# A change to a kernel

A Trainium2 kernel in Tile for eight cores. Each change is traced through the code before it is run; then its result is given, and at the end why.

## The inputs

From the reference program:

~~~python
kernel_name = 'mk_flamingo_gated_d1_seqx_r4_4faa87'
~~~

The reference program's inputs, by name, type and shape, before any split over the cores:

~~~text
x: bfloat16 [8, 512, 256]
ctx_1024: bfloat16 [8, 512, 256]
g_xattn: bfloat16 [1]
g_ffn: bfloat16 [1]
L0_xattn_wq: bfloat16 [256, 256]
L0_xattn_bq: bfloat16 [256]
L0_xattn_wk: bfloat16 [256, 256]
L0_xattn_bk: bfloat16 [256]
L0_xattn_wv: bfloat16 [256, 256]
L0_xattn_bv: bfloat16 [256]
L0_xattn_wo: bfloat16 [256, 256]
L0_xattn_bo: bfloat16 [256]
L0_xattn_pos_bias: bfloat16 [512, 512]
L0_xattn_gamma: bfloat16 [256]
L0_xattn_beta: bfloat16 [256]
L0_xattn_w1: bfloat16 [256, 1024]
L0_xattn_b1: bfloat16 [1024]
L0_xattn_w2: bfloat16 [1024, 256]
L0_xattn_b2: bfloat16 [256]
L0_ffn_W_r: bfloat16 [256, 256]
L0_ffn_W_k: bfloat16 [256, 256]
L0_ffn_W_v: bfloat16 [256, 256]
L0_ffn_mu_r: bfloat16 [256]
L0_ffn_mu_k: bfloat16 [256]
~~~

## The kernel

This version passes the check below. Lines that stand in the diff are not repeated here, as marked.

~~~python
from concourse import mybir
from concourse.libnrt import (
    PhysicalAddress,
    get_dma_mask_from_physical,
    logical_to_physical_core_id,
)
BF = mybir.dt.bfloat16
F32 = mybir.dt.float32
ALU = mybir.AluOpType
ACT = mybir.ActivationFunctionType
ET = mybir.EngineType
AX = mybir.AxisListType
P = 128
EPS = 1e-5
# ... lines 15 to 335 stand in the diff
~~~

## The check

Each version is built for the chip and then run in the instruction-level simulator with its race detector on. The run must end, and the outputs must be finite and agree with the reference within bounds. A version can fail by a data race, a semaphore race, a deadlock, NaN or inf, wrong values, a read of memory that it has not written, or a refusal by the build. The simulator fills memory that was never written with NaN and refuses most reads of bytes that still belong to an earlier tile. Tile gives a tile its slot at its first write; tiles of one tag take their slots in the order in which the code first writes them, while other ready work may be reordered; a deadlock over slots is found when the kernel is built.

## Change 1, to the kernel above

~~~diff
--- before.py
+++ after.py
@@ -15,321 +15,462 @@
 T = 512
 D = 256
 H = 1024
-S = 64
 NT = 4
+HT = 256
+LSC = 25
+LN2 = 0.6931471805599453
+ECLAMP = float(2.0 ** 30)
 def input_shard_spec():
     b = ("core_a", "core_b", "hbm")
     return {"x": (b, None, None), "ctx_1024": (b, None, None)}
 def kernel(tc, ins, outs):
     nc = tc.nc
-    out = outs[0]
-    pe, ve, sc, gp, sy = nc.tensor, nc.vector, nc.scalar, nc.gpsimd, nc.sync
     with (
         tc.sbuf_pool(name="const", bufs=1) as cp,
-        tc.sbuf_pool(name="work", bufs=1) as wp,
         tc.psum_pool(name="psum", bufs=8) as pp,
+        tc.manual_schedule(engines={ET.PE, ET.DVE, ET.Activation, ET.Pool, ET.SP}),
     ):
-        def ct(shape, dt, name):
-            return cp.tile(shape, dt, name=name)
-        def wt(shape, dt, name):
-            return wp.tile(shape, dt, name=name)
-        def ps(name, dt=F32):
-            return pp.tile([P, 512 if dt == F32 else 1024], dt, name=name, tag="ps")
-        sc.preload_act_table_set("natural_log_exp_and_others")
-        x_sb = ct([P, NT, D], BF, "x_sb")
-        c_sb = ct([P, NT, D], BF, "c_sb")
-        sy.dma_start(out=x_sb[:], in_=ins["x"][0].rearrange("(c p) d -> p c d", p=P))
-        sc.dma_start(out=c_sb[:], in_=ins["ctx_1024"][0].rearrange("(c p) d -> p c d", p=P))
-        def wload(name, eng, k, n):
-            t = ct([P, k, n], BF, "w_" + name)
-            eng.dma_start(out=t[:], in_=ins[name].rearrange("(k p) n -> p k n", p=P))
-            return t
-        wkv = ct([P, 2, 2 * D], BF, "wkv")
-        sy.dma_start(out=wkv[:, :, 0:D], in_=ins["L0_xattn_wk"].rearrange("(k p) n -> p k n", p=P))
-        sc.dma_start(out=wkv[:, :, D:2 * D], in_=ins["L0_xattn_wv"].rearrange("(k p) n -> p k n", p=P))
-        pos = wload("L0_xattn_pos_bias", gp, 4, T)
-        wq = wload("L0_xattn_wq", sy, 2, D)
-        vrow = ct([24, P], BF, "vrow")
-        vnames = [("L0_xattn_bq", 2), ("L0_xattn_gamma", 2), ("L0_xattn_beta", 2),
-                  ("L0_xattn_b1", 8), ("L0_ffn_mu_r", 2), ("L0_ffn_mu_k", 2)]
-        voff = {}
-        o = 0
-        for n, k in vnames:
-            voff[n] = o
-            gp.dma_start(out=vrow[o:o + k, :], in_=ins[n].rearrange("(k p) -> k p", p=P))
-            o += k
-        nv = o
-        rows = ct([1, 3, D], BF, "rows")
-        for i, n in enumerate(["L0_xattn_bv", "L0_xattn_bo", "L0_xattn_b2"]):
-            gp.dma_start(out=rows[:, i, :], in_=ins[n][None, :])
-        gb = ct([P, 2, D], BF, "gb")
-        gp.dma_start(out=gb[:, 0, :], in_=ins["L0_xattn_gamma"][None, :].to_broadcast([P, D]))
-        gp.dma_start(out=gb[:, 1, :], in_=ins["L0_xattn_beta"][None, :].to_broadcast([P, D]))
-        g_sb = ct([P, 2], BF, "g_sb")
-        gp.dma_start(out=g_sb[:, 0:1], in_=ins["g_xattn"][None, :].to_broadcast([P, 1]))
-        gp.dma_start(out=g_sb[:, 1:2], in_=ins["g_ffn"][None, :].to_broadcast([P, 1]))
-        wo = wload("L0_xattn_wo", sc, 2, D)
-        w1 = wload("L0_xattn_w1", sy, 2, H)
-        w2 = wload("L0_xattn_w2", sc, 8, D)
-        wr_n = wload("L0_ffn_W_r", sy, 2, D)
-        wk_n = wload("L0_ffn_W_k", sc, 2, D)
-        wv_n = wload("L0_ffn_W_v", sy, 2, D)
-        ones_f = ct([P, P], F32, "ones_f")
-        idf = ct([P, P], F32, "idf")
-        ve.memset(ones_f[:], 1.0)
-        gp.affine_select(out=idf[:], in_=ones_f[:], pattern=[[-1, P]], base=0, channel_multiplier=1,
-                         compare_op=ALU.is_equal, fill=0.0)
-        idb = ct([P, P], BF, "idb")
-        ve.tensor_copy(out=idb[:], in_=idf[:])
-        ones_r = ct([1, T], BF, "ones_r")
-        ve.memset(ones_r[:], 1.0)
-        eps_t = ct([P, 1], F32, "eps_t")
-        ve.memset(eps_t[:], EPS)
-        mhalf = ct([P, 1], F32, "mhalf")
-        ve.memset(mhalf[:], -0.5)
-        lnb = ct([P, 1], F32, "lnb")
-        LSC = 25
-        ve.memset(lnb[:], LSC * 0.6931471805599453)
-        tg = ct([P, 2], F32, "tg")
-        sc.activation(tg[:], g_sb[:], ACT.Exp, scale=2.0)
-        ve.tensor_scalar(out=tg[:], in0=tg[:], scalar1=1.0, scalar2=None, op0=ALU.add)
-        ve.reciprocal(out=tg[:], in_=tg[:])
-        ve.tensor_scalar(out=tg[:], in0=tg[:], scalar1=-2.0, scalar2=1.0, op0=ALU.mult, op1=ALU.add)
-        vps = ps("vps", BF)
-        pe.transpose(vps[:, 0:nv], vrow[0:nv, :], idb[0:nv, 0:nv])
-        vcol = ct([P, 24], F32, "vcol")
-        ve.tensor_copy(out=vcol[:, 0:nv], in_=vps[:, 0:nv])
-        def col(name, k):
-            return vcol[:, voff[name] + k:voff[name] + k + 1]
-        nbq = ct([P, 2], F32, "nbq")
-        ve.tensor_scalar(out=nbq[:], in0=vcol[:, voff["L0_xattn_bq"]:voff["L0_xattn_bq"] + 2],
-                         scalar1=-1.0, scalar2=None, op0=ALU.mult)
-        omu = ct([P, 4], F32, "omu")
-        ve.tensor_scalar(out=omu[:], in0=vcol[:, voff["L0_ffn_mu_r"]:voff["L0_ffn_mu_r"] + 4],
-                         scalar1=-1.0, scalar2=1.0, op0=ALU.mult, op1=ALU.add)
-        def rstd_pow(dst, var):
-            gp.tensor_scalar(out=dst, in0=var, scalar1=1.0, scalar2=EPS, op0=ALU.mult, op1=ALU.add)
-            gp.tensor_tensor(out=dst, in0=dst, in1=mhalf[:], op=ALU.pow)
-        st = wt([P, NT, 6], F32, "st")
-        mv = wt([P, NT, 2], F32, "mv")
-        rs = wt([P, NT], F32, "rs")
-        nmr = wt([P, NT], F32, "nmr")
-        emb = wt([P, NT, D], BF, "emb")
-        u = wt([P, NT, D], BF, "u_emb")
-        for c in range(NT):
+        emit(tc, nc, ins, outs[0], cp, pp)
+def emit(tc, nc, ins, out, cp, pp):
+    pe, ve, sc, gp, sy = nc.tensor, nc.vector, nc.scalar, nc.gpsimd, nc.sync
+    def sb(shape, dt, name):
+        return cp.tile(shape, dt, name=name)
+    def ps(name, dt=F32):
+        return pp.tile([P, 512 if dt == F32 else 1024], dt, name=name, tag="ps")
+    def mm(o, lhsT, rhs, start, stop):
+        pe.matmul(o, lhsT, rhs, start=start, stop=stop, skip_group_check=True)
+    x_sb = sb([P, NT, D], BF, "x_sb")
+    c_sb = sb([P, NT, D], BF, "c_sb")
+    xr = ins["x"][0].rearrange("(c p) d -> p c d", p=P)
+    cr = ins["ctx_1024"][0].rearrange("(c p) d -> p c d", p=P)
+    pos = ins["L0_xattn_pos_bias"]
+    wm = sb([P, NT, T], BF, "wm")
+    wkv = sb([P, 2, 2 * D], BF, "wkv")
+    def wload(name, eng, k, n):
+        t = sb([P, k, n], BF, "w_" + name)
+        eng.dma_start(out=t[:], in_=ins[name].rearrange("(k p) n -> p k n", p=P))
+        return t
+    roff = {}
+    rows = sb([1, 7 * D + H], BF, "rows")
+    r_o = [0]
+    def rload(name, n, eng=sy):
+        o = r_o[0]
+        r_o[0] += n
+        roff[name] = o
+        eng.dma_start(out=rows[:, o:o + n], in_=ins[name][None, :])
+    def row(name, a, b):
+        return rows[:, roff[name] + a:roff[name] + b]
+    pw = sb([P, NT, D], BF, "pw")
+    sy.dma_start(out=x_sb[:, 0:2, :], in_=xr[:, 0:2, :])
+    sc.dma_start(out=x_sb[:, 2:4, :], in_=xr[:, 2:4, :])
+    sy.dma_start(out=pw[:, 0, 64:256], in_=pos[0:128, 0:192])
+    for c in (1, 2):
+        (sy if c == 1 else sc).dma_start(out=pw[:, c, :], in_=pos[c * P:(c + 1) * P, c * P - 64:c * P + 192])
+    sy.dma_start(out=pw[:, 3, 0:192], in_=pos[384:512, 320:512])
+    sc.dma_start(out=c_sb[:], in_=cr)
+    sy.dma_start(out=wkv[:, :, 0:D], in_=ins["L0_xattn_wk"].rearrange("(k p) n -> p k n", p=P))
+    sy.dma_start(out=wkv[:, :, D:2 * D], in_=ins["L0_xattn_wv"].rearrange("(k p) n -> p k n", p=P))
+    wq = wload("L0_xattn_wq", sy, 2, D)
+    rload("L0_xattn_bq", D)
+    rload("L0_xattn_bv", D)
+    rload("L0_xattn_gamma", D)
+    rload("L0_xattn_beta", D)
+    rload("L0_xattn_b1", H)
+    wo = wload("L0_xattn_wo", sy, 2, D)
+    rload("L0_xattn_bo", D)
+    w1 = wload("L0_xattn_w1", sy, 2, H)
+    rows2 = sb([2, D], BF, "rows2")
+    sy.dma_start(out=rows2[0:1, :], in_=ins["L0_xattn_b2"][None, :])
+    sy.dma_start(out=rows2[1:2, :], in_=ins["L0_xattn_beta"][None, :])
+    rload("L0_ffn_mu_r", D)
+    rload("L0_ffn_mu_k", D)
+    g_sb = sb([P, 2], BF, "g_sb")
+    sy.dma_start(out=g_sb[:, 0:1], in_=ins["g_xattn"][None, :].to_broadcast([P, 1]))
+    sy.dma_start(out=g_sb[:, 1:2], in_=ins["g_ffn"][None, :].to_broadcast([P, 1]))
+    w2 = wload("L0_xattn_w2", sy, 8, D)
+    wr_n = wload("L0_ffn_W_r", sy, 2, D)
+    wk_n = wload("L0_ffn_W_k", sy, 2, D)
+    wv_n = wload("L0_ffn_W_v", sy, 2, D)
+    sc.preload_act_table_set("natural_log_exp_and_others")
+    onesb = sb([P, T], BF, "onesb")
+    ve.memset(onesb[:], 1.0)
+    ones_r = onesb[0:1, :]
+    idb = sb([P, P], BF, "idb")
+    gp.affine_select(out=idb[:], in_=onesb[:, 0:P], pattern=[[-1, P]], base=0, channel_multiplier=1,
+                     compare_op=ALU.is_equal, fill=0.0)
+    gp.memset(wm[:], 0.0)
+    eps_t = sb([P, 1], F32, "eps_t")
+    ve.memset(eps_t[:], EPS)
+    lnb = sb([P, 1], F32, "lnb")
+    ve.memset(lnb[:], LSC * LN2)
+    h2T = sb([P, 2, T + 1], BF, "h2T")
+    ve.memset(h2T[:, :, 0:1], 0.0)
+    wps = ps("warm")
+    for i in range(10):
+        mm(wps[:], onesb[:, 0:P], onesb[:], True, True)
+    st = sb([P, NT, 6], F32, "st")
+    mv = sb([P, NT, 2], F32, "mv")
+    rs = sb([P, NT], F32, "rs")
+    nmr = sb([P, NT], F32, "nmr")
+    u = sb([P, NT, D], BF, "u_emb")
+    embT = [sb([P, 2, HT], BF, f"embT{h}") for h in range(2)]
+    for h in range(2):
+        cs = (2 * h, 2 * h + 1)
+        for c in cs:
             ve.bn_stats(out=st[:, c, :], in_=x_sb[:, c, :])
+        for c in cs:
             ve.bn_aggr(out=mv[:, c, :], in_=st[:, c, :])
-        sc.activation(rs[:], mv[:, :, 1], ACT.Ln, bias=eps_t[:])
-        sc.activation(rs[:], rs[:], ACT.Exp, scale=-0.5)
-        ve.scalar_tensor_tensor(out=nmr[:], in0=mv[:, :, 0], scalar=-1.0, in1=rs[:], op0=ALU.mult, op1=ALU.mult)
-        for c in range(NT):
+        s2 = slice(2 * h, 2 * h + 2)
+        sc.activation(rs[:, s2], mv[:, s2, 1], ACT.Ln, bias=eps_t[:])
+        sc.activation(rs[:, s2], rs[:, s2], ACT.Exp, scale=-0.5)
+    for h in range(2):
+        cs = (2 * h, 2 * h + 1)
+        s2 = slice(2 * h, 2 * h + 2)
+        ve.scalar_tensor_tensor(out=nmr[:, s2], in0=mv[:, s2, 0], scalar=-1.0, in1=rs[:, s2], op0=ALU.mult, op1=ALU.mult)
+        for c in cs:
             ve.tensor_scalar(out=u[:, c, :], in0=x_sb[:, c, :], scalar1=rs[:, c:c + 1],
                              scalar2=nmr[:, c:c + 1], op0=ALU.mult, op1=ALU.add)
-            ve.tensor_tensor(out=emb[:, c, :], in0=u[:, c, :], in1=c_sb[:, c, :], op=ALU.add)
-        embT = wt([P, 2, T], BF, "embT")
-        for h in range(2):
-            tp = ps("tp_emb", BF)
-            for cc in range(2):
-                c = 2 * h + cc
-                for d in range(2):
-                    pe.transpose(tp[:, d * 256 + cc * P:d * 256 + cc * P + P], emb[:, c, d * P:(d + 1) * P], idb[:])
-            (sc.copy if h == 0 else ve.tensor_copy)(
-                embT[:, :, h * 256:(h + 1) * 256], tp[:, 0:512].rearrange("p (d t) -> p d t", d=2))
-        ew = wt([P, NT, T], BF, "ew")
-        wm = wt([P, NT, T], BF, "wm")
-        gp.affine_select(out=wm[:], in_=pos[:], pattern=[[P, NT], [-1, T]], base=S, channel_multiplier=1,
+    gp.affine_select(out=wm[:, 0, 0:192], in_=pw[:, 0, 64:256], pattern=[[-1, 192]], base=64, channel_multiplier=1,
+                     compare_op=ALU.is_gt, fill=0.0)
+    gp.affine_select(out=wm[:, 0, 0:192], in_=wm[:, 0, 0:192], pattern=[[1, 192]], base=64, channel_multiplier=-1,
+                     compare_op=ALU.is_gt, fill=0.0)
+    for c in (1, 2, 3):
+        n = 256 if c < 3 else 192
+        lo = c * P - 64
+        gp.affine_select(out=wm[:, c, lo:lo + n], in_=pw[:, c, 0:n], pattern=[[-1, n]], base=128, channel_multiplier=1,
                          compare_op=ALU.is_gt, fill=0.0)
-        gp.affine_select(out=wm[:], in_=wm[:], pattern=[[-P, NT], [1, T]], base=S, channel_multiplier=-1,
+        gp.affine_select(out=wm[:, c, lo:lo + n], in_=wm[:, c, lo:lo + n], pattern=[[1, n]], base=0, channel_multiplier=-1,
                          compare_op=ALU.is_gt, fill=0.0)
-        nmw = wt([P, NT], F32, "nmw")
-        ve.tensor_reduce(out=nmw[:], in_=wm[:], axis=AX.X, op=ALU.max, negate=True)
-        for c in range(NT):
-            sc.activation(ew[:, c, :], wm[:, c, :], ACT.Exp, bias=nmw[:, c:c + 1])
-        ewT = wt([P, NT, T], BF, "ewT")
-        for jc in range(NT):
-            tp = ps("tp_ew", BF)
+    nmw = sb([P, NT], F32, "nmw")
+    for c in range(NT):
+        lo, n = (0, 192) if c == 0 else ((c * P - 64), 256 if c < 3 else 192)
+        ve.tensor_reduce(out=nmw[:, c:c + 1], in_=wm[:, c, lo:lo + n], axis=AX.X, op=ALU.max, negate=True)
+    for h in range(2):
+        ep = ps(f"E{h}")
+        n = 0
+        for d in range(2):
+            for ci in range(2):
+                c = 2 * h + ci
+                o = ep[:, d * HT + ci * P:d * HT + (ci + 1) * P]
+                mm(o, c_sb[:, c, d * P:(d + 1) * P], idb[:], True, False)
+                mm(o, u[:, c, d * P:(d + 1) * P], idb[:], False, True)
+        sc.copy(embT[h][:], ep[:].rearrange("p (d t) -> p d t", d=2))
+    kmp = sb([P, 2, 2], F32, "kmp")
+    for h in range(2):
+        kp = ps(f"kT{h}")
+        for dc in range(2):
+            for k in range(2):
+                mm(kp[:, dc * HT:(dc + 1) * HT], wkv[:, k, dc * P:(dc + 1) * P], embT[h][:, k, :], k == 0, k == 1)
+        ve.tensor_reduce(out=kmp[:, h, :], in_=kp[:].rearrange("p (a t) -> p a t", a=2), axis=AX.X, op=ALU.max)
+    kmx = sb([P, 2], F32, "kmx")
+    ve.tensor_tensor(out=kmx[:], in0=kmp[:, 0, :], in1=kmp[:, 1, :], op=ALU.max)
+    dmx = sb([P, 2, P], BF, "dmx")
+    for dc in range(2):
+        ve.tensor_scalar(out=dmx[:, dc, :], in0=idb[:], scalar1=kmx[:, dc:dc + 1], scalar2=-1.0, op0=ALU.mult, op1=ALU.mult)
+    ew = sb([P, NT, T], BF, "ew")
+    for c in range(NT):
+        sc.activation(ew[:, c, :], wm[:, c, :], ACT.Exp, bias=nmw[:, c:c + 1])
+    eq = [sb([P, 2 * HT], F32, f"eq{h}") for h in range(2)]
+    qps = []
+    for h in range(2):
+        qp = ps(f"q{h}")
+        for dc in range(2):
+            o = qp[:, dc * HT:(dc + 1) * HT]
+            mm(o, row("L0_xattn_bq", dc * P, (dc + 1) * P), ones_r[:, 0:HT], True, False)
+            for k in range(2):
+                mm(o, wq[:, k, dc * P:(dc + 1) * P], embT[h][:, k, :], False, k == 1)
+        qps.append(qp)
+    ekv = sb([P, NT, 2 * D], BF, "ekv")
+    kvps = []
+    for c in range(NT):
+        kv = ps(f"kv{c}")
+        e = embT[c // 2]
+        cs = slice((c % 2) * P, (c % 2 + 1) * P)
+        for k in range(2):
+            mm(kv[:], e[:, k, cs], wkv[:, k, :], k == 0, False)
+        mm(kv[:, D:2 * D], ones_r[:, 0:P], row("L0_xattn_bv", 0, D), False, True)
+        kvps.append(kv)
+    for c in range(NT):
+        kv = kvps[c]
+        for dc in range(2):
+            mm(kv[:, dc * P:(dc + 1) * P], onesb[:, 0:P], dmx[:, dc, :], False, True)
+        sc.activation(ekv[:, c, 0:D], kv[:, 0:D], ACT.Exp)
+        ve.tensor_tensor(out=ekv[:, c, D:2 * D], in0=ekv[:, c, 0:D], in1=kv[:, D:2 * D], op=ALU.mult)
+    ewT = [sb([P, 2, T], BF, f"ewT{i}") for i in range(2)]
+    for i in range(2):
+        tp = ps(f"tp_ew{i}", BF)
+        for jj in range(2):
+            jc = 2 * i + jj
             for c in range(NT):
-                pe.transpose(tp[:, c * P:(c + 1) * P], ew[:, c, jc * P:(jc + 1) * P], idb[:])
-            (sc.copy if jc % 2 == 0 else ve.tensor_copy)(ewT[:, jc, :], tp[:, 0:T])
-        kmx = wt([P, 2], F32, "kmx")
-        for dc in range(2):
-            kp = ps("kT")
-            for k in range(2):
-                pe.matmul(kp[:], wkv[:, k, dc * P:(dc + 1) * P], embT[:, k, :], start=(k == 0), stop=(k == 1))
-            ve.tensor_reduce(out=kmx[:, dc:dc + 1], in_=kp[:], axis=AX.X, op=ALU.max, negate=True)
-        mrow = wt([1, 2 * D], BF, "mrow")
-        mps = ps("mps")
-        for dc in range(2):
-            pe.matmul(mps[0:1, dc * P:(dc + 1) * P], kmx[:, dc:dc + 1], idf[:], start=True, stop=True)
-        ve.tensor_copy(out=mrow[:, 0:D], in_=mps[0:1, 0:D])
-        ve.tensor_copy(out=mrow[:, D:2 * D], in_=rows[:, 0, :])
-        ekv = wt([P, NT, 2 * D], BF, "ekv")
-        for c in range(NT):
-            kvp = ps("kv")
-            for k in range(2):
-                pe.matmul(kvp[:], embT[:, k, c * P:(c + 1) * P], wkv[:, k, :], start=(k == 0), stop=False)
-            pe.matmul(kvp[:], ones_r[:, 0:P], mrow[:], start=False, stop=True)
-            sc.activation(ekv[:, c, 0:D], kvp[:, 0:D], ACT.Exp)
-            ve.tensor_tensor(out=ekv[:, c, D:2 * D], in0=ekv[:, c, 0:D], in1=kvp[:, D:2 * D], op=ALU.mult)
-        eq = wt([P, 2, T], F32, "eq")
-        for dc in range(2):
-            qp = ps("qT")
-            for k in range(2):
-                pe.matmul(qp[:], wq[:, k, dc * P:(dc + 1) * P], embT[:, k, :], start=(k == 0), stop=(k == 1))
-            sc.activation(eq[:, dc, :], qp[:], ACT.Exp, scale=-1.0, bias=nbq[:, dc:dc + 1])
-            gp.tensor_scalar(out=eq[:, dc, :], in0=eq[:, dc, :], scalar1=float(2.0 ** 30), scalar2=1.0,
-                             op0=ALU.min, op1=ALU.add)
-        yT = wt([P, 2, T], BF, "yT")
-        lm = wt([P, 2, T], F32, "lm")
-        for dc in range(2):
-            dp = ps("den")
-            for jc in range(NT):
-                pe.matmul(dp[:], ekv[:, jc, dc * P:(dc + 1) * P], ewT[:, jc, :], start=(jc == 0), stop=(jc == 3))
-            ve.tensor_tensor(out=lm[:, dc, :], in0=eq[:, dc, :], in1=dp[:], op=ALU.mult)
-            sc.activation(lm[:, dc, :], lm[:, dc, :], ACT.Ln, scale=float(2.0 ** LSC))
-            sc.activation(lm[:, dc, :], lm[:, dc, :], ACT.Exp, scale=-1.0, bias=lnb[:])
-            np_ = ps("num")
-            for jc in range(NT):
-                pe.matmul(np_[:], ekv[:, jc, D + dc * P:D + (dc + 1) * P], ewT[:, jc, :], start=(jc == 0), stop=(jc == 3))
-            ve.tensor_tensor(out=yT[:, dc, :], in0=lm[:, dc, :], in1=np_[:], op=ALU.mult)
-        wrT = ct([P, 2, 2, D], BF, "wrT")
-        wkT = ct([P, 2, 2, D], BF, "wkT")
-        wvT = ct([P, 2, D], BF, "wvT")
-        for wi, (wn, dst) in enumerate([(wr_n, wrT), (wk_n, wkT), (wv_n, wvT)]):
-            tp = ps("tp_w", BF)
-            for cc in range(2):
-                for dd in range(2):
-                    pe.transpose(tp[:, cc * D + dd * P:cc * D + (dd + 1) * P], wn[:, dd, cc * P:(cc + 1) * P], idb[:])
-            for cc in range(2):
-                src = tp[:, cc * D:(cc + 1) * D]
-                if wi == 2:
-                    ve.tensor_scalar(out=dst[:, cc, :], in0=src, scalar1=tg[:, 1:2], scalar2=None, op0=ALU.mult)
+                pe.transpose(tp[:, jj * T + c * P:jj * T + (c + 1) * P], ew[:, c, jc * P:(jc + 1) * P], idb[:])
+        if i == 0:
+            sc.copy(ewT[i][:], tp[:].rearrange("p (a t) -> p a t", a=2))
+        else:
+            ve.tensor_copy(out=ewT[i][:], in_=tp[:].rearrange("p (a t) -> p a t", a=2))
+    for h in range(2):
+        sc.activation(eq[h][:], qps[h][:], ACT.Exp, scale=-1.0)
+        gp.tensor_scalar(out=eq[h][:], in0=eq[h][:], scalar1=ECLAMP, scalar2=0.0, op0=ALU.min, op1=ALU.max)
+    yT = [sb([P, 2, HT], BF, f"yT{h}") for h in range(2)]
+    lm = [sb([P, 2 * HT], F32, f"lm{h}") for h in range(2)]
+    dens, nums = [], []
+    for h in range(2):
+        for kind, lst in (("den", dens), ("num", nums)):
+            t = ps(f"{kind}{h}")
+            off = 0 if kind == "den" else D
+            for dc in range(2):
+                for jc in range(NT):
+                    mm(t[:, dc * HT:(dc + 1) * HT], ekv[:, jc, off + dc * P:off + (dc + 1) * P],
+                       ewT[jc // 2][:, jc % 2, h * HT:(h + 1) * HT], jc == 0, jc == 3)
+            lst.append(t)
+    def aft(h):
+        ve.scalar_tensor_tensor(out=lm[h][:], in0=eq[h][:], scalar=1.0, in1=dens[h][:], op0=ALU.add, op1=ALU.mult)
+        sc.activation(lm[h][:], lm[h][:], ACT.Ln, scale=float(2.0 ** LSC))
+        sc.activation(lm[h][:], lm[h][:], ACT.Exp, scale=-1.0, bias=lnb[:])
+        ve.tensor_tensor(out=yT[h][:].rearrange("p a t -> p (a t)"), in0=lm[h][:], in1=nums[h][:], op=ALU.mult)
+    vps = ps("vps")
+    n = 0
+    for nm in ("L0_xattn_gamma", "L0_xattn_beta", "L0_ffn_mu_r", "L0_ffn_mu_k"):
+        for k in range(2):
+            mm(vps[:, n:n + 1], row(nm, k * P, (k + 1) * P), ones_r[:, 0:1], True, True)
+            n += 1
+    vcol = sb([P, 8], F32, "vcol")
+    ve.tensor_copy(out=vcol[:], in_=vps[:, 0:8])
+    bcol = sb([P, 2], BF, "bcol")
+    ve.tensor_copy(out=bcol[:], in_=vps[:, 2:4])
+    omu = sb([P, 4], F32, "omu")
+    ve.tensor_scalar(out=omu[:], in0=vcol[:, 4:8], scalar1=-1.0, scalar2=1.0, op0=ALU.mult, op1=ALU.add)
+    tg = sb([P, 2], F32, "tg")
+    sc.activation(tg[:], g_sb[:], ACT.Exp, scale=2.0)
+    ve.tensor_scalar(out=tg[:], in0=tg[:], scalar1=1.0, scalar2=None, op0=ALU.add)
+    ve.reciprocal(out=tg[:], in_=tg[:])
+    ve.tensor_scalar(out=tg[:], in0=tg[:], scalar1=-2.0, scalar2=1.0, op0=ALU.mult, op1=ALU.add)
+    aft(0)
+    w1g = sb([P, 2, H], BF, "w1g")
+    dgm = sb([P, 2, P], BF, "dgm")
+    for k in range(2):
+        gp.tensor_scalar(out=w1g[:, k, :], in0=w1[:, k, :], scalar1=vcol[:, k:k + 1], scalar2=1.0, op0=ALU.mult, op1=ALU.mult)
+        gp.tensor_scalar(out=dgm[:, k, :], in0=idb[:], scalar1=vcol[:, k:k + 1], scalar2=1.0, op0=ALU.mult, op1=ALU.mult)
+    b1p = ps("b1p")
+    for hh in range(8):
+        o = b1p[:, hh:hh + 1]
+        mm(o, row("L0_xattn_b1", hh * P, (hh + 1) * P), ones_r[:, 0:1], True, False)
+        for k in range(2):
+            mm(o, w1[:, k, hh * P:(hh + 1) * P], bcol[:, k:k + 1], False, k == 1)
+    b1c = sb([P, 8], F32, "b1c")
+    ve.tensor_copy(out=b1c[:], in_=b1p[:, 0:8])
+    gbp = ps("gbp")
+    mm(gbp[:, 0:D], ones_r[:, 0:P], row("L0_xattn_gamma", 0, D), True, True)
+    mm(gbp[:, D:2 * D], ones_r[:, 0:P], row("L0_xattn_beta", 0, D), True, True)
+    gbt = sb([P, 2 * D], F32, "gbt")
+    ve.tensor_scalar(out=gbt[:], in0=gbp[:], scalar1=tg[:, 0:1], scalar2=None, op0=ALU.mult)
+    gam = gbt[:, 0:D]
+    aft(1)
+    xp = sb([P, NT, D], F32, "xp")
+    for c in range(NT):
+        gp.tensor_tensor(out=xp[:, c, :], in0=gbt[:, D:2 * D], in1=x_sb[:, c, :], op=ALU.add)
+    ahT = [sb([P, 2, HT], BF, f"ahT{h}") for h in range(2)]
+    hT = [sb([P, 8, HT], BF, f"hT{h}") for h in range(2)]
+    x1 = [sb([P, D], F32, f"x1_{c}") for c in range(NT)]
+    ob = [sb([P, D], BF, f"ob{c}") for c in range(NT)]
+    sm = {}
+    def stats(src, nm):
+        s6 = sb([P, 6], F32, nm + "_s6")
+        m2 = sb([P, 2], F32, nm + "_m2")
+        r = sb([P, 1], F32, nm + "_r")
+        ve.bn_stats(out=s6[:], in_=src)
+        ve.bn_aggr(out=m2[:], in_=s6[:])
+        sc.activation(r[:], m2[:, 1:2], ACT.Ln, bias=eps_t[:])
+        sc.activation(r[:], r[:], ACT.Exp, scale=-0.5)
+        sm[nm] = (m2[:, 0:1], r[:])
+    zs = {}
+    def z_mm(c):
+        zp = ps(f"z{c}")
+        h, cs = c // 2, slice((c % 2) * P, (c % 2 + 1) * P)
+        mm(zp[:, 0:D], ones_r[:, 0:P], row("L0_xattn_bo", 0, D), True, False)
+        for d in range(2):
+            mm(zp[:, d * P:(d + 1) * P], embT[h][:, d, cs], idb[:], False, False)
+        for d in range(2):
+            mm(zp[:, 0:D], yT[h][:, d, cs], wo[:, d, :], False, d == 1)
+        zs[c] = zp
+    ahs = {}
+    def z_norm(c):
+        mu, r = sm[f"n1_{c}"]
+        ah = sb([P, D], BF, f"ah{c}")
+        ve.tensor_scalar(out=ah[:], in0=zs[c][:, 0:D], scalar1=mu, scalar2=r, op0=ALU.subtract, op1=ALU.mult)
+        ahs[c] = ah
+    def z_tr(h):
+        tp = ps(f"tp_a{h}", BF)
+        for ci in range(2):
+            for d in range(2):
+                pe.transpose(tp[:, d * HT + ci * P:d * HT + (ci + 1) * P], ahs[2 * h + ci][:, d * P:(d + 1) * P], idb[:])
+        sc.copy(ahT[h][:], tp[:, 0:2 * HT].rearrange("p (d t) -> p d t", d=2))
+    def ff1(h):
+        for j in range(4):
+            hp = ps(f"h{h}_{j}")
+            for jj in range(2):
+                hh = 2 * j + jj
+                for k in range(2):
+                    mm(hp[:, jj * HT:(jj + 1) * HT], w1g[:, k, hh * P:(hh + 1) * P], ahT[h][:, k, :], k == 0, k == 1)
+            for jj in range(2):
+                hh = 2 * j + jj
+                src = hp[:, jj * HT:(jj + 1) * HT]
+                if j % 2 == 0:
+                    sc.activation(hT[h][:, hh, :], src, ACT.Relu, bias=b1c[:, hh:hh + 1])
                 else:
-                    mu = voff["L0_ffn_mu_r"] + 2 * wi + cc
-                    ve.tensor_scalar(out=dst[:, cc, 0, :], in0=src, scalar1=vcol[:, mu:mu + 1], scalar2=None, op0=ALU.mult)
-                    ve.tensor_scalar(out=dst[:, cc, 1, :], in0=src, scalar1=omu[:, 2 * wi + cc:2 * wi + cc + 1],
-                                     scalar2=None, op0=ALU.mult)
-        gam = ct([P, D], F32, "gam")
-        ve.tensor_scalar(out=gam[:], in0=gb[:, 0, :], scalar1=tg[:, 0:1], scalar2=None, op0=ALU.mult)
-        btg = ct([P, D], F32, "btg")
-        ve.tensor_scalar(out=btg[:], in0=gb[:, 1, :], scalar1=tg[:, 0:1], scalar2=None, op0=ALU.mult)
-        xp = ct([P, NT, D], F32, "xp")
-        for c in range(NT):
-            gp.tensor_tensor(out=xp[:, c, :], in0=btg[:], in1=x_sb[:, c, :], op=ALU.add)
-        sc.preload_act_table_set("sigmoid_and_others")
-        aT = wt([P, 2, T], BF, "aT")
-        hT = wt([P, 8, T], BF, "hT")
-        h2T = wt([P, 2, T + 1], BF, "h2T")
-        ve.memset(h2T[:, :, 0:1], 0.0)
-        x1 = wt([P, NT, D], F32, "x1")
-        ob = wt([P, NT, D], BF, "ob")
-        def ln_stats(src, nm):
-            s6 = wt([P, 6], F32, nm + "_s6")
-            m2 = wt([P, 2], F32, nm + "_m2")
-            r = wt([P, 1], F32, nm + "_r")
-            ve.bn_stats(out=s6[:], in_=src)
-            ve.bn_aggr(out=m2[:], in_=s6[:])
-            rstd_pow(r[:], m2[:, 1:2])
-            return m2[:, 0:1], r[:]
-        for c in range(NT):
-            ts = slice(c * P, (c + 1) * P)
-            zp = ps("z")
-            pe.matmul(zp[:, 0:D], ones_r[:, 0:P], rows[:, 1, :], start=True, stop=False)
-            for d in range(2):
-                pe.matmul(zp[:, d * P:(d + 1) * P], embT[:, d, ts], idb[:], start=False, stop=False, skip_group_check=True)
-            pe.matmul(zp[:, 0:D], yT[:, 0, ts], wo[:, 0, :], start=False, stop=False)
-            pe.matmul(zp[:, 0:D], yT[:, 1, ts], wo[:, 1, :], start=False, stop=True)
-            mu, r = ln_stats(zp[:, 0:D], f"ln1_{c}")
-            ah = wt([P, D], BF, f"ah{c}")
-            ve.tensor_scalar(out=ah[:], in0=zp[:, 0:D], scalar1=mu, scalar2=r, op0=ALU.subtract, op1=ALU.mult)
-            tp = ps("tp_a", BF)
-            for d in range(2):
-                pe.transpose(tp[:, d * P:(d + 1) * P], ah[:, d * P:(d + 1) * P], idb[:])
-            for d in range(2):
-                sc.activation(aT[:, d, ts], tp[:, d * P:(d + 1) * P], ACT.Identity,
-                              scale=col("L0_xattn_gamma", d), bias=col("L0_xattn_beta", d))
-        for half in range(2):
-            hs = slice(half * 256, (half + 1) * 256)
-            for j in range(4):
-                hp = ps("h")
-                for jj in range(2):
-                    hh = 2 * j + jj
-                    for k in range(2):
-                        pe.matmul(hp[:, jj * 256:(jj + 1) * 256], w1[:, k, hh * P:(hh + 1) * P], aT[:, k, hs],
-                                  start=(k == 0), stop=(k == 1), skip_group_check=True)
-                for jj in range(2):
-                    hh = 2 * j + jj
-                    if jj == 0:
-                        sc.activation(hT[:, hh, hs], hp[:, jj * 256:(jj + 1) * 256], ACT.Relu, bias=col("L0_xattn_b1", hh))
-                    else:
-                        ve.tensor_scalar(out=hT[:, hh, hs], in0=hp[:, jj * 256:(jj + 1) * 256], scalar1=col("L0_xattn_b1", hh),
-                                         scalar2=0.0, op0=ALU.add, op1=ALU.max)
-        for c in range(NT):
-            ts = slice(c * P, (c + 1) * P)
-            zp = ps("z2")
-            pe.matmul(zp[:, 0:D], ones_r[:, 0:P], rows[:, 2, :], start=True, stop=False)
-            for d in range(2):
-                pe.matmul(zp[:, d * P:(d + 1) * P], aT[:, d, ts], idb[:], start=False, stop=False, skip_group_check=True)
-            for hh in range(8):
-                pe.matmul(zp[:, 0:D], hT[:, hh, ts], w2[:, hh, :], start=False, stop=(hh == 7))
-            mu, r = ln_stats(zp[:, 0:D], f"ln2_{c}")
-            yv = wt([P, D], F32, f"yv{c}")
-            ve.scalar_tensor_tensor(out=yv[:], in0=zp[:, 0:D], scalar=mu, in1=gam[:], op0=ALU.subtract, op1=ALU.mult)
-            ve.scalar_tensor_tensor(out=x1[:, c, :], in0=yv[:], scalar=r, in1=xp[:, c, :], op0=ALU.mult, op1=ALU.add)
-            mu, r = ln_stats(x1[:, c, :], f"ln3_{c}")
-            hh2 = wt([P, D], BF, f"hh2{c}")
-            ve.tensor_scalar(out=hh2[:], in0=x1[:, c, :], scalar1=mu, scalar2=r, op0=ALU.subtract, op1=ALU.mult)
-            tp = ps("tp_h2", BF)
-            for d in range(2):
-                pe.transpose(tp[:, d * P:(d + 1) * P], hh2[:, d * P:(d + 1) * P], idb[:])
-            sc.copy(h2T[:, :, 1 + c * P:1 + (c + 1) * P], tp[:, 0:256].rearrange("p (d t) -> p d t", d=2))
-            rp = ps("r")
+                    ve.tensor_scalar(out=hT[h][:, hh, :], in0=src, scalar1=b1c[:, hh:hh + 1], scalar2=0.0,
+                                     op0=ALU.add, op1=ALU.max)
+    wrT = sb([P, 2, 2, D], BF, "wrT")
+    wkT = sb([P, 2, 2, D], BF, "wkT")
+    wvT = sb([P, 2 * D], BF, "wvT")
+    def prep_w(wi):
+        wn = (wr_n, wk_n, wv_n)[wi]
+        tp = ps(f"tp_w{wi}", BF)
+        for cc in range(2):
+            for dd in range(2):
+                pe.transpose(tp[:, cc * D + dd * P:cc * D + (dd + 1) * P], wn[:, dd, cc * P:(cc + 1) * P], idb[:])
+        if wi == 2:
+            ve.tensor_scalar(out=wvT[:], in0=tp[:, 0:2 * D], scalar1=tg[:, 1:2], scalar2=None, op0=ALU.mult)
+            return
+        pl = sb([P, 2, D], BF, f"wpl{wi}")
+        sc.copy(pl[:].rearrange("p a d -> p (a d)"), tp[:, 0:2 * D])
+        dst = (wrT, wkT)[wi]
+        for cc in range(2):
+            i = 2 * wi + cc
+            gp.tensor_scalar(out=dst[:, cc, 0, :], in0=pl[:, cc, :], scalar1=vcol[:, 4 + i:5 + i], scalar2=1.0,
+                             op0=ALU.mult, op1=ALU.mult)
+            gp.tensor_scalar(out=dst[:, cc, 1, :], in0=pl[:, cc, :], scalar1=omu[:, i:i + 1], scalar2=1.0,
+                             op0=ALU.mult, op1=ALU.mult)
+    prep_w(0)
+    z_mm(0)
+    z_mm(1)
+    stats(zs[0][:, 0:D], "n1_0")
+    stats(zs[1][:, 0:D], "n1_1")
+    z_norm(0)
+    z_norm(1)
+    prep_w(1)
+    z_tr(0)
+    z_mm(2)
+    z_mm(3)
+    stats(zs[2][:, 0:D], "n1_2")
+    stats(zs[3][:, 0:D], "n1_3")
+    ff1(0)
+    z_norm(2)
+    z_norm(3)
+    z_tr(1)
+    prep_w(2)
+    t_ = {}
+    def s_a(c):
+        zp = ps(f"z2_{c}")
+        h, cs = c // 2, slice((c % 2) * P, (c % 2 + 1) * P)
+        mm(zp[:, 0:D], onesb[0:2, 0:P], rows2[:], True, False)
+        for d in range(2):
+            mm(zp[:, d * P:(d + 1) * P], ahT[h][:, d, cs], dgm[:, d, :], False, False)
+        for hh in range(8):
+            mm(zp[:, 0:D], hT[h][:, hh, cs], w2[:, hh, :], False, hh == 7)
+        stats(zp[:, 0:D], f"n2_{c}")
+        t_["z2", c] = zp
+    def s_b(c):
+        yv = sb([P, D], F32, f"yv{c}")
+        ve.scalar_tensor_tensor(out=yv[:], in0=t_["z2", c][:, 0:D], scalar=sm[f"n2_{c}"][0], in1=gam,
+                                op0=ALU.subtract, op1=ALU.mult)
+        t_["yv", c] = yv
+    def s_c(c):
+        ve.scalar_tensor_tensor(out=x1[c][:], in0=t_["yv", c][:], scalar=sm[f"n2_{c}"][1], in1=xp[:, c, :],
+                                op0=ALU.mult, op1=ALU.add)
+        stats(x1[c][:], f"n3_{c}")
+    def s_d(c):
+        mu, r = sm[f"n3_{c}"]
+        hh2 = sb([P, D], BF, f"hh2{c}")
+        ve.tensor_scalar(out=hh2[:], in0=x1[c][:], scalar1=mu, scalar2=r, op0=ALU.subtract, op1=ALU.mult)
+        tp = ps(f"tp_h{c}", BF)
+        for d in range(2):
+            pe.transpose(tp[:, d * P:(d + 1) * P], hh2[:, d * P:(d + 1) * P], idb[:])
+        sc.copy(h2T[:, :, 1 + c * P:1 + (c + 1) * P], tp[:, 0:2 * P].rearrange("p (d t) -> p d t", d=2))
+    def s_e(c):
+        kp = ps(f"k2_{c}")
+        for dd in range(2):
             n = 0
-            for s in range(2):
+            for s in (1, 0):
                 for k in range(2):
                     sl = slice(1 - s + c * P, 1 - s + (c + 1) * P)
-                    pe.matmul(rp[:, 0:D], h2T[:, k, sl], wrT[:, k, s, :], start=(n == 0), stop=(n == 3))
+                    mm(kp[:, dd * P:(dd + 1) * P], wkT[:, k, s, dd * P:(dd + 1) * P], h2T[:, k, sl], n == 0, n == 3)
                     n += 1
-            rsig = wt([P, D], F32, f"rsig{c}")
-            sc.activation(rsig[:], rp[:, 0:D], ACT.Sigmoid)
-            kp = ps("k2")
-            for dd in range(2):
-                n = 0
-                for s in range(2):
-                    for k in range(2):
-                        sl = slice(1 - s + c * P, 1 - s + (c + 1) * P)
-                        pe.matmul(kp[:, dd * P:(dd + 1) * P], wkT[:, k, s, dd * P:(dd + 1) * P], h2T[:, k, sl],
-                                  start=(n == 0), stop=(n == 3), skip_group_check=True)
-                        n += 1
-            ka = wt([P, D], F32, f"ka{c}")
-            sc.activation(ka[:], kp[:, 0:D], ACT.Relu)
-            kaT = wt([P, D], BF, f"kaT{c}")
-            ve.tensor_tensor(out=kaT[:], in0=ka[:], in1=ka[:], op=ALU.mult)
-            vp = ps("v2")
+        rp = ps(f"r_{c}")
+        n = 0
+        for s in (1, 0):
             for k in range(2):
-                pe.matmul(vp[:, 0:D], kaT[:, k * P:(k + 1) * P], wvT[:, k, :], start=(k == 0), stop=(k == 1))
-            fo = wt([P, D], F32, f"fo{c}")
-            ve.tensor_tensor(out=fo[:], in0=rsig[:], in1=vp[:, 0:D], op=ALU.mult)
-            ve.tensor_tensor(out=ob[:, c, :], in0=fo[:], in1=x1[:, c, :], op=ALU.add)
-        recv = wt([P, 8, NT, D], BF, "recv")
-        with tc.collective(replica_groups=[list(range(8))], shared_outs=[recv[:]], sems=1) as cc:
-            (sem,) = cc.sems
-            for arm in tc.SwitchCoreId([ET.Pool, ET.SP, ET.Activation], n=256):
+                sl = slice(1 - s + c * P, 1 - s + (c + 1) * P)
+                mm(rp[:, 0:D], h2T[:, k, sl], wrT[:, k, s, :], n == 0, n == 3)
+                n += 1
+        ka = sb([P, D], BF, f"ka{c}")
+        sc.activation(ka[:], kp[:, 0:D], ACT.Relu)
+        er = sb([P, D], F32, f"er{c}")
+        sc.activation(er[:], rp[:, 0:D], ACT.Exp, scale=-1.0)
+        gp.tensor_scalar(out=er[:], in0=er[:], scalar1=ECLAMP, scalar2=0.0, op0=ALU.min, op1=ALU.max)
+        t_["ka", c], t_["er", c] = ka, er
+    def s_f(c):
+        ka, er = t_["ka", c], t_["er", c]
+        kaT = sb([P, D], BF, f"kaT{c}")
+        ve.tensor_tensor(out=kaT[:], in0=ka[:], in1=ka[:], op=ALU.mult)
+        vp = ps(f"v2_{c}")
+        for k in range(2):
+            mm(vp[:, 0:D], kaT[:, k * P:(k + 1) * P], wvT[:, k * D:(k + 1) * D], k == 0, k == 1)
+        sc.activation(er[:], er[:], ACT.Ln, bias=1.0)
+        sc.activation(er[:], er[:], ACT.Exp, scale=-1.0)
+        t_["v", c] = vp
+    def s_g(c):
+        fo = sb([P, D], F32, f"fo{c}")
+        ve.tensor_tensor(out=fo[:], in0=t_["er", c][:], in1=t_["v", c][:, 0:D], op=ALU.mult)
+        ve.tensor_tensor(out=ob[c][:], in0=fo[:], in1=x1[c][:], op=ALU.add)
+    recv = [sb([P, 7, D], BF, f"recv{c}") for c in range(NT)]
+    with tc.collective(replica_groups=[list(range(8))], shared_outs=[r[:] for r in recv], sems=NT) as cc:
+        def send(c):
+            rows_c = slice(c * P, (c + 1) * P)
+            for arm in tc.SwitchCoreId([ET.Pool, ET.SP], n=256):
                 rank = arm.logical % 8
                 if rank == 0:
-                    sy.dma_start(out=out[0].rearrange("(c p) d -> p c d", p=P), in_=ob[:])
-                    n = 0
-                    for r in range(1, 8):
-                        lg = arm.logical + r
-                        n += 16 if r < 4 else 8
-                    cc.wait_entry_barrier(synchronizes=[recv[:]])
-                    cc.wait_inc(sem, n, acquire=[recv[:]])
-                    for r in range(1, 8):
-                        (sy if r % 2 else sc).dma_start(out=out[r].rearrange("(c p) d -> p c d", p=P), in_=recv[:, r, :, :])
+                    sy.dma_start(out=out[0, rows_c, :], in_=ob[c][:])
+                    if c == 0:
+                        cc.wait_entry_barrier(synchronizes=[r[:] for r in recv])
+                    cc.wait_inc(cc.sems[c], 3 * 16 + 4 * 8, acquire=[recv[c][:]])
+                    sy.dma_start(out=out[1:8, rows_c, :].rearrange("r p d -> p r d"), in_=recv[c][:])
                 else:
                     dst = logical_to_physical_core_id(arm.logical - rank, arm.node_id_4 & 1, trn_type="TRN2")
                     pa = PhysicalAddress.from_phys(dst)
                     mask = get_dma_mask_from_physical(int(arm) % 128, dst)
                     assert bin(mask).count("1") == (16 if rank < 4 else 8)
-                    cc.remote_dma(recv[:, rank, :, :], ob[:], remote_sem=sem, pid=pa.pnc, routing_id=pa.rid,
-                                  dma_engine_mask=mask)
+                    cc.remote_dma(recv[c][:, rank - 1, :], ob[c][:], remote_sem=cc.sems[c], pid=pa.pnc,
+                                  routing_id=pa.rid, dma_engine_mask=mask)
+        s_a(0)
+        s_b(0)
+        s_a(1)
+        s_c(0)
+        s_b(1)
+        ff1(1)
+        s_d(0)
+        s_c(1)
+        s_e(0)
+        s_a(2)
+        s_d(1)
+        s_f(0)
+        s_b(2)
+        s_e(1)
+        s_c(2)
+        s_g(0)
+        send(0)
+        s_a(3)
+        s_f(1)
+        s_b(3)
+        s_d(2)
+        s_g(1)
+        send(1)
+        s_c(3)
+        s_e(2)
+        s_d(3)
+        s_f(2)
+        s_e(3)
+        s_g(2)
+        send(2)
+        s_f(3)
+        s_g(3)
+        send(3)
~~~

### Trace

1. Hunks in order.
 - Constants: `S` goes; `HT`, `LSC`, `LN2`, `ECLAMP` come.
 - Body: `tc.manual_schedule` over five engines, and all SBUF tiles in `cp` with bufs=1. PSUM keeps tag "ps" with 8 bufs.
 - Loads: windowed `pw`, a flat `rows` [1, 7D+H], `rows2`.
 - Attention: embedding, k, q, den and num per half, kv per chunk. `dmx` replaces `mrow`.
 - FFN: `w1g`, `b1c`, `dgm` fold gamma and beta.
 - Tail: stages `s_a`..`s_g`; four `recv` tiles and four semaphores.

2. Row offsets. `rload` runs for bq, bv, gamma, beta, b1, bo, mu_r, mu_k. That is seven D plus one H, 1792+1024 = 2816, equal to the width. b2 and beta go to `rows2` partitions 0 and 1. Every `row(name, ...)` names a loaded row.

3. Does the windowed mask match? For c=0, `base=64, channel_multiplier=1`, pattern -1 keeps 64+p-j>0, and the second select keeps 64-p+j>0. For c=1, lo=64, j=64+jj and i=128+p, so i-j = p+64-jj. The tests 128+p-jj>0 and jj-p>0 are again |i-j|<64. For c=3, lo=320 and n=192 ends at 512. `pw[:, 0, 0:64]` and `pw[:, 3, 192:256]` are never loaded, and no select reads them: c=0 reads 64:256, c=3 reads 0:192. Outside the windows `gp.memset(wm[:], 0.0)` supplies the zeros, before the selects on Pool. The maximum over a window equals the row maximum, because each window holds an out-of-band zero (row 127 has columns 0..63).

4. PSUM accumulation bits. The Trainium skill's PSUM page says a start clears the bits of the whole bank on the written quadrants, so an interleaved start would lose partial sums. In `E0`, each 128-column region gets its start and its accumulate before the next start. The same holds for kT, q, den (dc outer, jc inner), b1p, h and k2. In kv, the start is the full 512 columns at k=0. The bias add and the later `mm(kv[:, dc * P:(dc + 1) * P], onesb[:, 0:P], dmx[:, dc, :], False, True)` have no start, and nothing else starts in that bank between them, since kv0..kv3 hold four different slots. The bits remain set, so the late add accumulates. z and z2 have a single start over 0:D.

5. Is the shift value right? `onesb[:, 0:P]` transposed times diag(-kmax) sums each column over partitions and gives -kmax[n] on every token row. `kmx` is the un-negated maximum and `scalar2=-1.0` turns it. The bv half lands in D:2D.

6. Sigmoid and division. q includes bq, then Exp with scale -1, a clamp to 2^30, and `(eq + 1) * den` in one `scalar_tensor_tensor`. Ln and Exp with `lnb` give the reciprocal. The later `er` path is Ln(er+1) and Exp(-x), a sigmoid. Ln, Exp and Relu all sit in the preloaded set or are filler in every set. `bias=1.0` is an immediate; the Trainium skill allows immediate scale and bias.

7. FFN folding. relu(w1ᵀ(γ·ah+β)+b1) becomes `w1g` with `b1c` = b1 + w1ᵀβ; `bcol` takes `vps[:, 2:4]`, the beta columns in the order gamma, beta, mu_r, mu_k. The residual is `dgm` times ah plus beta, with beta in `rows2` through `onesb[0:2, 0:P]`. `omu` uses columns 4:8 and index 2wi+cc, matching `vcol[:, 4 + i:5 + i]`. The terms agree.

8. Could manual order deadlock on the eight slots? Number the ps tiles in first-write order: warm 1, E 2-3, kT 4-5, q 6-7, kv 8-11, tp_ew 12-13, den0 14, num0 15, den1 16, num1 17, vps 18, b1p 19, gbp 20, tp_w0 21, z0 22, z1 23, tp_w1 24, tp_a0 25, z2 26, z3 27, h0 28-31, tp_a1 32, tp_w2 33, z2_0 34.
 Take a tile to reuse the slot eight back. den0 needs q0, whose reader `eq[0]` stands earlier. z0 needs den0, read in `aft(0)`; tp_w1 needs den1, read in `aft(1)`; h0_2 needs z0, read by `z_norm(0)`; all are earlier. Tile 34 needs z2, read by `z_norm(2)` before `s_a(0)`.
 Continuing: z2_1 35, h1 36-39, tp_h0 40, k2_0 41, r_0 42 (needs z2_0, `s_b(0)` done), z2_2 43 (needs z2_1, `s_b(1)` before `ff1(1)`), tp_h1 44, v2_0 45, k2_1 46, r_1 47, z2_3 48, v2_1 49, tp_h2 50, k2_2 51 (needs z2_2, `s_b(2)`), r_2 52, tp_h3 53 (needs v2_0, `s_g(0)`), v2_2 54, k2_3 55, r_3 56 (needs z2_3, `s_b(3)`), v2_3 57 (needs v2_1, `s_g(1)`). Every releasing read precedes its reuser in the text, so waits only point backwards and no cycle forms.

9. Token shift. `s_e(0)` with s=1 reads `h2T` columns 0..127; column 0 comes from the memset. `s_e(1)` reads 128..255, where 128 is token 127 from `s_d(0)`. `s_e(3)` follows `s_d(3)` and `s_d(2)`. No column is read unwritten.

10. Operand legality. GpSimd touches `eq`, `w1`, `idb`, `gbt`, `pl`, `er` and others: all SBUF. VectorE two-input operations take at most one PSUM input each: eq with dens, lm with nums, z2 with gam, er with v, ekv with kv. Transposes go to bf16 tiles of 1024 elements, exactly one bank, and `tp_ew` fills it; even unit runs satisfy the transpose rule. Does any bank have ACT and DVE reading together? In `ff1` a bank belongs to one engine by `j % 2`; kv's DVE read needs ACT's `ekv`. The E and ewT copies are sole readers.

11. Space. The largest tiles are `recv` 14336 bytes, hT 8192, rows 5632; the remainder are about 4 KiB or less, for a sum of roughly 150 KiB. That is far below 208 KiB.

12. Communication. Each semaphore c gets three increments of 16 and four of 8, so 80, equal to `3 * 16 + 4 * 8`. Slot `rank - 1` runs 0..6 and is read back as `out[1:8, rows_c, :]`. One semaphore per chunk keeps waits from being met by another chunk's increments. Can the entry barrier at c==0 serve later chunks? It lists every `recv` tile, and those have no earlier user. Each `ob[c]` is written in `s_g(c)` before `send(c)`. On Pool, `send(0)` waits for `s_g(0)`, whose `er` clamp was issued earlier on Pool, in `s_e(0)`; `send(1)` likewise follows `s_e(1)`. On rank 0, SP blocks on peers, but no later compute needs SP. The internals of the barrier are not shown.

13. Weighing. No traced place fails. The riskiest new access is the late start-free add into kv, closed by `mm(kv[:], e[:, k, cs], wkv[:, k, :], k == 0, False)` having set the bits with no later start in that bank. Residual risk lies in the compute interleaved with four switch blocks inside the collective, and in the added bf16 roundings. The forecast is a pass.

Verdict before the run: it passes the check (chance of passing: 77 in 100).

### Result

The version produced NaN or inf.

~~~text
concourse.bass_interp.WorkerFailure: Worker process crashed during simulation: 1 (exit code 1)
Worker 1 raised bass_rust.NonfiniteError: dt.float32@r_0_686_set:[[512, 128], [1, 256]]_acted has 124 nonfinite elements, 0.37841796875%
~~~

## Trying a fix

The message says that worker 1 crashed on a nonfinite activation result for `r_0`: 124 of 128 x 256 = 32768 elements, 0.378 percent. The only activation that reads `rp` is `sc.activation(er[:], rp[:, 0:D], ACT.Exp, scale=-1.0)` in `s_e(0)`. An fp32 exponential overflows once `-r` passes about 88.7. The scattered count fits that. The `ECLAMP` minimum on Pool stands after the Exp and comes too late. The change set this off by replacing `ACT.Sigmoid`, which saturates. The repair has to bound the exponent before Exp. `rp` lies in PSUM, so VectorE must do it, not Pool. The Exp of q is unguarded too, but the passing version takes it of the same q.

~~~diff
--- before.py
+++ after.py
@@ -406,5 +406,6 @@
         sc.activation(ka[:], kp[:, 0:D], ACT.Relu)
         er = sb([P, D], F32, f"er{c}")
-        sc.activation(er[:], rp[:, 0:D], ACT.Exp, scale=-1.0)
+        ve.tensor_scalar(out=er[:], in0=rp[:, 0:D], scalar1=-30.0 * LN2, scalar2=None, op0=ALU.max)
+        sc.activation(er[:], er[:], ACT.Exp, scale=-1.0)
         gp.tensor_scalar(out=er[:], in0=er[:], scalar1=ECLAMP, scalar2=0.0, op0=ALU.min, op1=ALU.max)
         t_["ka", c], t_["er", c] = ka, er
~~~

With r held at or above `-30.0 * LN2`, Exp gives at most about 2^30, the bound that `ECLAMP` already sets, so the sigmoid is unchanged beyond about 1e-9. No tile is added. VectorE gains one read of `rp`, which ScalarE no longer touches, and it waits only for work earlier in the text, so no cycle arises. What remains is what the crash hid: the bf16 `ka`, the interleaved sends and their orderings, none of them yet run to the end. Chance of passing: 77 in 100.

The patched version passed the check.

The run confirms that the overflow was the fault of the failing version; the patched version was not run on a chip. The patch bounds the exponent with one more VectorE instruction per chunk, so the inf never arises. It only satisfies the check: the `ECLAMP` minimum already turned that inf into 2^30, so the sigmoid that follows stays essentially the same. "so VectorE must do it" is false: ScalarE also reads PSUM and could bound `rp`. The Pool clamp on `er` is now nearly redundant. The Exp into `eq` has the same unguarded form and could be bounded likewise.

## Why change 1 failed

The rule that decides the case comes from the message: an activation result must itself be finite, whatever the next instruction does with it.

In the earlier passing kernel r went through `ACT.Sigmoid`, which exposes no exponential. There `eq` also had Exp before a min, and likely its inputs were small enough.

On a chip, only the checker objects: min with 2^30 turns inf into 2^30, and the sigmoid becomes about 1e-9 (not run).

The trace in hindsight. Step 6 went wrong. It wrote "Exp with scale -1, a clamp to 2^30" for q and called the `er` path "a sigmoid", checking algebra and table sets but never the range before the clamp. It assumed that a later min makes an earlier Exp safe. The removed `ACT.Sigmoid` shows that r had no exposed exponential before, and `ECLAMP` itself shows that large values were expected. How large r gets is not printed, but the risk was visible, and the check lists "NaN or inf" among the ways in which a version fails.

Step 13 therefore ranked the kv add and bf16 rounding above the real risk. The patched version passed with both in place.

Step 12 is right that SP blocks on peers on rank 0, but it does not say what blocks it: `cc.wait_inc` only declares a count, and it is the DMA on SP reading `recv[c]` that waits for it.

Step 11's sum of 150 KiB is too high: the printed SBUF tiles add up to about 130 KiB per partition, and its 14336 bytes for `recv` and 8192 for `hT` are totals over four and two tiles. Its conclusion, that this is below 208 KiB, holds.

Recounted, the slot numbers of step 8 and the 80 of step 12 hold.

To carry over. When a change replaces a built-in sigmoid by Exp followed by a clamp, check the range of the Exp output itself, because this checker rejects an inf that the next instruction would have removed. Bounding the argument before Exp avoids it.
